# A change to a kernel

A Trainium2 kernel in raw Bass. Each change is traced through the code before it is run; then its result is given, and at the end why.

## The kernel

This version passes the check below. Parts that the changes do not touch are left out, as marked.

~~~python
from contextlib import ExitStack
import numpy as np
# ... lines 3 to 8 stand in the diff
ALU = mybir.AluOpType
ACT = mybir.ActivationFunctionType
AX = mybir.AxisListType
P = 128
D = 128
B = 16
NH, HD = 8, 16
VW = HD + 1
LAYERS = 4
S_IMG, S_TXT = 64, 77
S_ALL = S_IMG + S_TXT
K_JOINT = S_ALL // 2 + 1
IMG_TILES = B * S_IMG // P
TXT_TOKENS = B * S_TXT
TXT_TILES = -(-TXT_TOKENS // P)
TILES = IMG_TILES + TXT_TILES
LAST_ROWS = TXT_TOKENS - (TXT_TILES - 1) * P
COLS = TILES * P
T0 = IMG_TILES * P
FF = 4
E = 16
# ... lines 30 to 35 stand in the diff
EXP_CAP = 30.0
def groups_of(first, count):
    return [(t, min(4, first + count - t)) for t in range(first, first + count, 4)]
TXT_GROUPS = groups_of(IMG_TILES, TXT_TILES)
ALL_GROUPS = groups_of(0, TILES)
NG = len(TXT_GROUPS)
NA = len(ALL_GROUPS)
C_ID, C_CAUSAL, C_JOINT, C_MASKL, C_HEAD, C_POS = 0, 128, 205, 276, 353, 361
# ... lines 44 to 47 left out
V_ALL = 10
# ... lines 49 to 70 left out
def build(nc, a, out):
    ctx = ExitStack()
    with ctx:
        def sb(name, shape, dt=F32):
            return ctx.enter_context(nc.sbuf_tensor(name, shape, dt))
        def sem(name):
            return ctx.enter_context(nc.semaphore(name))
        const = sb("const", [P, C_ALL])
        ident = const[:, C_ID:C_ID + P]
# ... lines 80 to 86 left out
        eps_t = sb("eps_t", [P, TILES])
        half_t = sb("half_t", [P, TILES])
        x_tok = sb("x_tok", [P, TILES, D])
        x_norm = sb("x_norm", [P, TILES, D])
        hT = sb("hT", [P, COLS])
        qT = sb("qT", [P, COLS])
        kT = sb("kT", [P, COLS])
        uT = sb("uT", [P, COLS])
        ctxT = sb("ctxT", [P, COLS])
        stats = sb("stats", [P, TILES, 6])
        mv = sb("mv", [P, TILES, 2])
        wait_carrier = sb("wait_carrier", [1, 1])
# ... lines 99 to 105 stand in the diff
        pad_in = probsT[:].rearrange("p a b k -> p (a b k)")
# ... lines 107 to 157 stand in the diff
        s_masks = sem("s_masks")
        s_dve = sem("s_dve")
        s_act = sem("s_act")
        noise_ready = sem("noise_ready")
        tokw_ready = sem("tokw_ready")
        tok_psum = sem("tok_psum")
# ... lines 164 to 175 left out
        hT_sb = sem("hT_sb")
# ... lines 177 to 179 left out
        bias_added = sem("bias_added")
# ... lines 181 to 194 left out
        w2_psum = sem("w2_psum")
# ... lines 196 to 200 left out
        gates_sb = sem("gates_sb")
        gT_psum = sem("gT_psum")
        gT_sb = sem("gT_sb")
        g_psum, up_psum, gb_psum = sem("g_psum"), sem("up_psum"), sem("gb_psum")
        silu_sb = sem("silu_sb")
        su_sb = sem("su_sb")
        hg_sb = sem("hg_sb")
        d_psum = sem("d_psum")
        oT_sb = sem("oT_sb")
        oT_psum = sem("oT_psum")
        final_sb = sem("final_sb")
# ... lines 212 to 218 left out
        def joint_units():
            units = []
            for b in range(B):
                keys = kview(b % 2, K_JOINT)
                units.append(Unit(S_IMG, S_IMG, b * S_IMG, keys, v_joint[:, b], ident_bf[0:S_IMG, :],
                                  txt_mask[0:S_IMG, 0, 0:S_IMG], (b % 2) * S_IMG, b))
                units.append(Unit(S_TXT, K_JOINT, T0 + b * S_TXT, keys, v_joint[:, b], ident_bf[0:S_TXT, :],
                                  joint_mask[0:S_TXT, :], 2 * S_IMG + (b % 2) * S_TXT, b))
            return units
# ... lines 228 to 230 left out
        def attend_pe(pe, units, at, kexp_at):
            n = len(units)
            for i in range(n + 3):
                if i < n:
# ... lines 235 to 238 left out
                    for half in range(2):
                        s = 2 * (i % 2) + half
                        dst = ps[0:u.nq, s, 0:4 * u.nk]
# ... lines 242 to 248 left out
                if 0 <= i - 1 < n:
                    u, j = units[i - 1], i - 1
                    pe.wait_ge(probs_sb, at(j + 1))
                    if j >= 1:
                        pe.wait_ge(pTa_sb, at(j))
                    for h in range(NH):
                        if h == 4 and j >= 1:
                            pe.wait_ge(pTb_sb, at(j))
# ... lines 257 to 262 left out
                if 0 <= i - 2 < n:
                    u, j = units[i - 2], i - 2
                    pe.wait_ge(pTa_sb, at(j + 1))
                    if j >= 1:
                        pe.wait_ge(ctx_sb, at(j))
                    for h in range(NH):
                        if h == 4:
                            pe.wait_ge(pTb_sb, at(j + 1))
# ... lines 271 to 275 left out
                if i < n:
                    u = units[i]
                    pe.wait_ge(max_sb, at(i + 1))
# ... lines 279 to 284 left out
                            start=False, stop=True, skip_group_check=True)
                    last.then_inc(shifted_psum, 1)
                if 0 <= i - 3 < n:
                    u, j = units[i - 3], i - 3
                    pe.wait_ge(ctx_sb, at(j + 1))
                    if j % 4 == 0 and j >= 4:
# ... lines 291 to 297 stand in the diff
                    u, j = units[i - 1], i - 1
                    act.wait_ge(pTb_psum, at(j + 1))
                    if j >= 2:
                        act.wait_ge(o_psum, at(j - 1))
                    nc.scalar.activation(probsT[0:u.nk, j % 2, 1, 0:4 * u.nq], ps[0:u.nk, 5, 0:4 * u.nq],
                                         ACT.Copy).then_inc(pTb_sb, 1)
                if i < n:
                    u = units[i]
                    act.wait_ge(shifted_psum, at(i + 1))
                    if i >= 2:
                        act.wait_ge(pTb_psum, at(i - 1))
                    nc.scalar.activation(probs[0:u.nq, i % 2, :, 0:4 * u.nk], scores_at(i, u),
                                         ACT.Exp).then_inc(probs_sb, 1)
# ... lines 311 to 316 stand in the diff
                if i < n:
                    u = units[i]
                    dve.wait_ge(scores_psum, at(i + 1))
                    nc.vector.tensor_reduce(
                        neg_max[0:u.nq, i % 2, :].rearrange("p (a h) -> p a h", a=2),
                        scores_at(i, u).rearrange("p a (h k) -> p a h k", h=4),
                        AX.X, ALU.max, negate=True).then_inc(max_sb, 1)
                if 0 <= i - 1 < n:
                    u, j = units[i - 1], i - 1
                    dve.wait_ge(pTa_psum, at(j + 1))
                    if j >= 2:
                        dve.wait_ge(o_psum, at(j - 1))
                    nc.vector.tensor_copy(probsT[0:u.nk, j % 2, 0, 0:4 * u.nq],
                                          ps[0:u.nk, 4, 0:4 * u.nq]).then_inc(pTa_sb, 1)
                if 0 <= i - 2 < n:
                    u, j = units[i - 2], i - 2
                    dve.wait_ge(o_psum, at(j + 1))
                    o = ps[0:u.nq, 6, 0:NH * VW].rearrange("p (h w) -> p h w", h=NH)
                    nc.vector.reciprocal(r_den[0:u.nq, :], o[:, :, HD]).then_inc(rden_sb, 1)
                    dve.wait_ge(rden_sb, at(j + 1))
                    if j >= 2:
                        dve.wait_ge(c_psum, at(j - 1))
                    nc.vector.tensor_tensor(
                        ctx_sb_t[0:u.nq, j % 2, :].rearrange("p (h w) -> p h w", h=NH), o[:, :, 0:HD],
                        r_den[0:u.nq, :].unsqueeze(2).broadcast_to([u.nq, NH, HD]),
                        ALU.mult).then_inc(ctx_sb, 1)
        def spread_keys(slot, nk, parts):
            at, dst = 0, kview(slot, nk)
# ... lines 345 to 350 left out
        def norm_dve(dve, groups, at):
# ... lines 352 to 355 left out
            dve.wait_ge(ln_stats, at.norm())
# ... lines 357 to 361 left out
            for k, (t0, nt) in enumerate(groups):
                dve.wait_ge(ln_rstd, at(k + 1))
# ... lines 364 to 367 left out
        def norm_pool(pool, groups, at):
            for k, (t0, nt) in enumerate(groups):
                s = slice(t0, t0 + nt)
                pool.wait_ge(ln_mv, at(k + 1))
                nc.gpsimd.tensor_tensor(veps[:, s], mv[:, s, 1], eps_t[:, s], ALU.add).then_inc(ln_eps, 1)
                pool.wait_ge(ln_eps, at(k + 1))
                nc.gpsimd.tensor_tensor(rstd[:, s], veps[:, s], half_t[:, s], ALU.pow).then_inc(ln_rstd, 1)
# ... lines 375 to 384 left out
                                        weights, start=True, stop=True)
            return last
        def row_of(r, n, rows=P):
            return r[0:rows].unsqueeze(1).broadcast_to([rows, n, r.shape[1]])
        block = ctx.enter_context(nc.Block())
        @block.sync
# ... lines 391 to 399 stand in the diff
            sp.dma_start(tok_sw[:].rearrange("p m c o -> p (m c o)"), a["tok_sw"]).then_inc(s_tokin, 16)
            sp.dma_start(tok_w3[:], a["tok_w3"]).then_inc(s_tokin, 16)
            sp.dma_start(tok_b[:], a["tok_b"]).then_inc(s_tokin, 16)
            sp.dma_start(patches[:].rearrange("p c t -> p (c t)"), a["patches"]).then_inc(s_tokin, 16)
            sp.dma_start(jrow[:], a["jrow"].broadcast_to([P, JR_ALL])).then_inc(s_joint, 16)
            sp.dma_start(pad_in[PAD_ROW:PAD_ROW + 1, :], a["pad_row"]).then_inc(s_txtin, 16)
            sp.dma_start(pad_col[0:S_TXT, :], a["pad_col"]).then_inc(s_txtin, 16)
# ... lines 407 to 409 left out
            sp.dma_start(x_norm[0:LAST_ROWS, TILES - 1, :], a["pos"][n9:TXT_TOKENS, :]).then_inc(s_pos, 16)
            sp.dma_start(w_qkv_t[:], a["w_qkv"][0:P, :]).then_inc(s_wqkv, 16)
            sp.dma_start(vec[:], a["vec"][0:P, :]).then_inc(s_vec, 16)
            sp.dma_start(row[:], a["row"][0:1, :].broadcast_to([P, 3 * D])).then_inc(s_row, 16)
            sp.dma_start(w_o_t[:], a["w_o"][0:P, :]).then_inc(s_wo, 16)
            sp.dma_start(w_1_t[:], a["w_1"][0:P, :]).then_inc(s_w1, 16)
            sp.dma_start(w_2_t[:].rearrange("p f d -> p (f d)"), a["w_2"][0:P, :]).then_inc(s_w2, 16)
            with sp.Fori(1, LAYERS) as l:
                lo = l * P
                sp.wait_ge(v_psum, l * 4)
                sp.dma_start(w_qkv_t[:], a["w_qkv"][bass.ds(lo, P), :]).then_inc(s_wqkv, 16)
                sp.wait_ge(wo_psum, l * NG)
                sp.dma_start(w_o_t[:], a["w_o"][bass.ds(lo, P), :]).then_inc(s_wo, 16)
                sp.wait_ge(w1_psum, l * (NG * FF))
                sp.dma_start(w_1_t[:], a["w_1"][bass.ds(lo, P), :]).then_inc(s_w1, 16)
                sp.wait_ge(gelu_sb, l * (NG * FF))
                sp.dma_start(vec[:], a["vec"][bass.ds(lo, P), :]).then_inc(s_vec, 16)
                sp.wait_ge(bias_added, l * 2)
                sp.dma_start(row[:], a["row"][bass.ds(l, 1), :].broadcast_to([P, 3 * D])).then_inc(s_row, 16)
# ... lines 429 to 434 stand in the diff
                             x_tok[:, bass.ds(c * CHUNK_TILES, CHUNK_TILES), :]).then_inc(s_out, 16)
            sp.wait_ge(s_out, 16 * CHUNKS)
# ... lines 437 to 455 stand in the diff
                for b in range(B):
                    if b == 0:
                        pool.wait_ge(k_sb, l * NG + NG)
                    if b >= 2:
                        pool.wait_ge(scores_psum, l * B + (b - 1))
                    spread_keys(b % 2, S_TXT, [(T0 + b * S_TXT, S_TXT)])
                    if b == 3:
                        pool.wait_ge(xn_ready, l * (2 * NG) + NG)
                        pool.wait_ge(s_row, l * 16 + 16)
                        nc.gpsimd.tensor_tensor(x_tok[:, IMG_TILES:, :], x_tok[:, IMG_TILES:, :],
                                                row_of(row[:, R_BO:R_BO + D], TXT_TILES),
                                                ALU.add).then_inc(bias_added, 1)
                norm_pool(pool, TXT_GROUPS, lambda k: l * (2 * NG) + NG + k)
                pool.wait_ge(xn_ready, l * (2 * NG) + 2 * NG)
                nc.gpsimd.tensor_tensor(x_tok[:, IMG_TILES:, :], x_tok[:, IMG_TILES:, :],
                                        row_of(row[:, R_B2:R_B2 + D], TXT_TILES),
                                        ALU.add).then_inc(bias_added, 1)
            base = LAYERS * 2 * NG
            norm_pool(pool, TXT_GROUPS, lambda k: base + k)
            norm_pool(pool, ALL_GROUPS, lambda k: base + NG + k)
            for b in range(B):
                if b == 0:
                    pool.wait_ge(k_sb, LAYERS * NG + NA)
                if b >= 2:
                    pool.wait_ge(scores_psum, LAYERS * B + 2 * (b - 1))
                spread_keys(b % 2, K_JOINT, [(b * S_IMG, S_IMG), (T0 + b * S_TXT, K_JOINT - S_IMG)])
                if b == 3:
                    pool.wait_ge(xn_ready, base + NG + NA)
# ... lines 484 to 497 stand in the diff
            act.wait_ge(s_act, 2)
            nc.scalar.activation(noise_root[:], noise_abs[:], ACT.Sqrt).then_inc(noise_ready, 1)
            for c in range(2):
                act.wait_ge(tok_min, c + 1)
                nc.scalar.activation(gelu_t[:, 0, 2 * c, :], gelu_t[:, 0, 2 * c + 1, :],
                                     ACT.Exp).then_inc(tok_exp, 1)
            def text_ctx(g):
                w = 4 * S_TXT
                nc.scalar.activation(ctxT[:, T0 + g * w:T0 + (g + 1) * w], ps[:, 7, 0:w],
                                     ACT.Copy).then_inc(ctxT_sb, 1)
            def joint_ctx(g):
                wi, wt = 2 * S_IMG, 2 * S_TXT
                nc.scalar.activation(ctxT[:, g * wi:(g + 1) * wi], ps[:, 7, 0:wi], ACT.Copy)
                nc.scalar.activation(ctxT[:, T0 + g * wt:T0 + (g + 1) * wt], ps[:, 7, wi:wi + wt],
                                     ACT.Copy).then_inc(ctxT_sb, 1)
            def norm_out(groups, at, banks, gain, shift):
                for k, (t0, nt) in enumerate(groups):
                    act.wait_ge(xT_psum, at(k + 1))
                    dst, src = hT[:, t0 * P:(t0 + nt) * P], ps[:, banks[k], 0:nt * P]
                    if gain is None:
                        ins = nc.scalar.activation(dst, src, ACT.Copy)
                    else:
                        ins = nc.scalar.activation(dst, src, ACT.Identity, bias=shift, scale=gain)
                    ins.then_inc(hT_sb, 1)
            with act.Fori(0, LAYERS) as l:
# ... lines 523 to 525 left out
                for g, (t0, nt) in enumerate(TXT_GROUPS):
                    act.wait_ge(k_psum, l * NG + (g + 1))
                    nc.scalar.activation(kT[:, t0 * P:(t0 + nt) * P], ps[:, (6, 7, 0)[g], 0:nt * P],
                                         ACT.Identity, bias=vec[:, V_BK:V_BK + 1]).then_inc(k_sb, 1)
# ... lines 530 to 532 left out
                for g, (t0, nt) in enumerate(TXT_GROUPS):
                    if g == 2:
                        act.wait_ge(w2_psum, l * NG + 1)
                    for f in range(FF):
                        j = g * FF + f
                        act.wait_ge(w1_psum, l * (NG * FF) + (j + 1))
                        nc.scalar.activation(gelu_t[:, g % 2, f, 0:nt * P], ps[:, (6, 7, 0, 1, 2)[j % 5], 0:nt * P],
                                             ACT.Gelu, bias=vec[:, V_BF + f:V_BF + f + 1]).then_inc(gelu_sb, 1)
            base = LAYERS * 2 * NG
            act.wait_ge(s_joint, 48)
            norm_out(ALL_GROUPS, lambda k: base + k, (0, 1, 2, 3, 4), None, None)
            for g, (t0, nt) in enumerate(ALL_GROUPS):
                act.wait_ge(k_psum, LAYERS * NG + g + 1)
                nc.scalar.activation(kT[:, t0 * P:(t0 + nt) * P], ps[:, 6, 0:nt * P], ACT.Identity,
                                     bias=jvec[:, JV_BK:JV_BK + 1]).then_inc(k_sb, 1)
# ... lines 548 to 576 stand in the diff
            pe.wait_ge(s_const, 16)
            for c in range(2):
                for m in range(2):
                    for h in range(2):
                        last = nc.tensor.matmul(ps[:, 2 * m + c, :], tok_w[:, m, h, :],
# ... lines 582 to 590 left out
            with pe.Fori(0, LAYERS) as l:
                norm_pe(pe, TXT_GROUPS, lambda k: l * (2 * NG) + k, (0, 1, 2))
                pe.wait_ge(s_wqkv, l * 16 + 16)
                for g, (t0, nt) in enumerate(TXT_GROUPS):
                    pe.wait_ge(hT_sb, l * (2 * NG) + (g + 1))
# ... lines 596 to 615 left out
                for g, (t0, nt) in enumerate(TXT_GROUPS):
                    project_tokens(w_o_t[:], ctxT, t0, nt, 3 + g).then_inc(wo_psum, 1)
# ... lines 618 to 632 left out
                def ffn_out(g):
                    t0, nt = TXT_GROUPS[g]
                    pe.wait_ge(gelu_sb, l * (NG * FF) + FF * (g + 1))
# ... lines 636 to 640 left out
                    last.then_inc(w2_psum, 1)
# ... lines 642 to 649 left out
            base = LAYERS * 2 * NG
            norm_pe(pe, ALL_GROUPS, lambda k: base + NG + k, (0, 1, 2, 3, 4))
            pe.wait_ge(s_joint, 48)
            for g, (t0, nt) in enumerate(ALL_GROUPS):
                pe.wait_ge(hT_sb, base + g + 1)
# ... lines 655 to 670 left out
            pe.wait_ge(q_sb, LAYERS * NG + NA)
            pe.wait_ge(k_sb, LAYERS * NG + NA)
            pe.wait_ge(u_sb, NA)
            pe.wait_ge(v_sb, LAYERS * 4 + 4)
            attend_pe(pe, joint_units(), Passed(LAYERS), lambda k: LAYERS * B + k)
            for g, (t0, nt) in enumerate(ALL_GROUPS):
# ... lines 677 to 683 stand in the diff
                                        start=True, stop=True)
            last.then_inc(lg_psum, 1)
# ... lines 686 to 727 stand in the diff
            def link(ins):
                chain[0] += 1
# ... lines 730 to 736 stand in the diff
            nc.vector.tensor_copy(txt_mask[0:PAD_ROW], row_of(const[:, C_CAUSAL:C_CAUSAL + S_TXT], B, PAD_ROW))
            r = slice(PAD_ROW, PAD_ROW + 1)
            nc.vector.tensor_scalar(txt_mask[r].rearrange("p b k -> p (b k)"), pad_in[r, :], 0.0, FAR,
                                    ALU.is_equal, ALU.mult)
            link(nc.vector.tensor_scalar(pad_col1[0:S_TXT, :], pad_col[0:S_TXT, :], 0.0, -1.0,
                                         ALU.is_equal, ALU.mult))
# ... lines 743 to 749 stand in the diff
            link(nc.vector.tensor_tensor(noise[:], noise_root[:], noise_sign[:], ALU.mult))
            for m in range(2):
                for h in range(2):
                    nc.vector.scalar_tensor_tensor(
                        tok_sw[:, m, h, :], tok_sw[:, m, h, :], noise[:, 2 * m + h:2 * m + h + 1],
# ... lines 755 to 760 left out
            nc.vector.tensor_tensor(tok_w[:], tok_w[:], tok_sw[:], ALU.add).then_inc(tokw_ready, 1)
# ... lines 762 to 766 left out
            nc.vector.tensor_tensor(x_tok[0:LAST_ROWS, TILES - 1, :], x_tok[0:LAST_ROWS, TILES - 1, :],
                                    x_norm[0:LAST_ROWS, TILES - 1, :], ALU.add).then_inc(x_upd, 1)
            for c in range(2):
                dve.wait_ge(tok_psum, c + 1)
                nc.vector.tensor_scalar(gelu_t[:, 0, 2 * c + 1, :], ps[:, c, :], tok_bn[:, 0:1], EXP_CAP,
                                        ALU.add, ALU.min).then_inc(tok_min, 1)
            for c in range(2):
# ... lines 774 to 782 left out
                nc.vector.scalar_tensor_tensor(gelu_t[:, 1, c, :], ps[:, 2 + c, :], tok_bn[:, 1:2], t,
                                               ALU.add, ALU.mult).then_inc(tok_mid, 1)
            for c in range(2):
                dve.wait_ge(tok_out, c + 1)
                nc.vector.tensor_tensor(x_tok[:, 4 * c:4 * c + 4, :],
                                        ps[:, 4 + c, :].rearrange("p (t d) -> p t d", t=4),
                                        row_of(pos_b[:], 4), ALU.add).then_inc(img_ready, 1)
# ... lines 790 to 819 left out
            base = LAYERS * 2 * NG
# ... lines 821 to 830 left out
            for g, (t0, nt) in enumerate(ALL_GROUPS):
                dve.wait_ge(q_psum, LAYERS * NG + g + 1)
# ... lines 833 to 835 left out
            for j in range(4):
                dve.wait_ge(v_psum, LAYERS * 4 + j + 1)
                nc.vector.tensor_tensor(
# ... lines 839 to 841 left out
                    .broadcast_to([K_JOINT, 4, NH, HD]), ALU.add).then_inc(v_sb, 1)
            attend_dve(dve, joint_units(), lambda k: LAYERS * B + k)
            for g, (t0, nt) in enumerate(ALL_GROUPS):
                s = slice(t0 * P, (t0 + nt) * P)
                dve.wait_ge(silu_ctx, g + 1)
                dve.wait_ge(u_sb, NA)
                nc.vector.tensor_tensor(uT[:, s], uT[:, s], hT[:, s], ALU.mult).then_inc(gated_sb, 1)
            dve.wait_ge(bias_added, 2 * LAYERS + 1)
            add_back(ALL_GROUPS, x_joint, lambda k: LAYERS * NG + k, wo_psum)
            dve.wait_ge(x_joint, NA)
# ... lines 852 to 860 left out
            for k in range(3):
                last = nc.vector.tensor_tensor(
                    (route, route2, route3)[k][:], row_of(const[:, C_IOTA:C_IOTA + E], TILES),
                    place[:, :, k:k + 1].broadcast_to([P, TILES, E]), ALU.is_equal)
            link(last)
            link(nc.vector.tensor_tensor(route[:], route[:], route2[:], ALU.add))
            link(nc.vector.tensor_tensor(route[:], route[:], route3[:], ALU.add))
            link(nc.vector.tensor_tensor(aff[:], aff[:], route[:], ALU.mult))
# ... lines 869 to 905 stand in the diff
    i, j = np.arange(S_TXT)[:, None], np.arange(S_TXT)[None, :]
    c[:S_TXT, C_CAUSAL:C_CAUSAL + S_TXT] = np.where(j > i, FAR, 0.0)
    i, j = S_IMG + np.arange(S_TXT)[:, None], np.arange(K_JOINT)[None, :]
    c[:S_TXT, C_JOINT:C_JOINT + K_JOINT] = np.where((j <= i) & (i + j <= S_ALL), 0.0, FAR)
    c[:S_TXT, C_MASKL:C_MASKL + S_TXT] = np.eye(S_TXT)
# ... lines 911 to 919 left out
def kernel(**inputs):
# ... lines 921 to 923 left out
    def t(name):
        return f[name]
# ... lines 926 to 930 left out
    tokens = t("x_txt").reshape(TXT_TOKENS)
    layers = range(LAYERS)
    arrays = {
# ... lines 934 to 952 left out
        "vec": np.concatenate([
            np.concatenate([np.stack([t("L0_txt_" + n)[l] for n in ("ln1_g", "ln1_b", "bq", "bk", "ln2_g", "ln2_b")],
                                     axis=1), t("L0_txt_b1")[l].reshape(FF, P).T], axis=1) for l in layers], axis=0),
        "row": np.concatenate([t("L0_txt_bv"), t("L0_txt_bo"), t("L0_txt_b2")], axis=1),
        "jw": np.concatenate([t("L0_attn_w_qkv").T, t("L0_attn_w_u").T, t("L0_attn_w_out").T], axis=1),
# ... lines 958 to 967 stand in the diff
    given, aps = {}, {}
    for name in _NAMES:
        v = np.ascontiguousarray(arrays[name])
        given["in_" + name] = v
        aps[name] = nc.dram_tensor("in_" + name, v.shape, mybir.dt.from_np(v.dtype), kind="ExternalInput").ap()
# ... lines 973 to 976 left out
~~~

## The check

Each version is built for the chip and then run in the instruction-level simulator with its race detector on. The run must end, and the outputs must be finite and agree with the reference within bounds. A version can fail by a data race, a semaphore race, a deadlock, NaN or inf, wrong values, a read of memory that it has not written, or a refusal by the build. The simulator fills memory that was never written with NaN and refuses most reads of bytes that still belong to an earlier tile. The race detector takes semaphore waits and drains, with what follows from them, as order. Queue order serves between TensorE's matmuls and transposes, except in the row-tile case below; on another engine it does not order a compute instruction's write after an earlier compute instruction's read, whatever the distance. It also counts as data races, when nothing orders them, two engines on one PSUM bank and 32-partition quadrant, reads included; two matmuls from different row tiles of one tiling mode into one bank and quadrant; and two Pool instructions in which different Q7 cores both read or both write the same 16 partitions, the cores being counted from each operand's start partition. A wait on an engine's compute instruction covers its earlier compute instructions. Most reads of SBUF or PSUM bytes last written under another tensor's name are refused, padding included.

## Change 1, to the kernel above

~~~diff
--- before.py
+++ after.py
@@ -3,6 +3,7 @@
 import concourse.bass as bass
 from concourse import mybir
 F32 = mybir.dt.float32
+F32R = mybir.dt.float32r
 BF16 = mybir.dt.bfloat16
 I32 = mybir.dt.int32
 U32 = mybir.dt.uint32
@@ -30,6 +31,8 @@
 CHUNK_TILES = 3
 CHUNK = CHUNK_TILES * P
 CHUNKS = TILES // CHUNK_TILES
+EW = 3 * D
+STAGE = 4
 EPS = 1e-5
 FAR = -1e30
 Q_SCALE = 1.0 / np.sqrt(HD)
@@ -99,7 +102,6 @@
         veps = sb("veps", [P, TILES])
         rstd = sb("rstd", [P, TILES])
         k_exp = sb("k_exp", [P, 2, NH * S_TXT])
-        v_txt = sb("v_txt", [P, B, NH, VW])
         v_joint = sb("v_joint", [P, B, NH, VW])
         probs = sb("probs", [P, 2, 2, 4 * S_TXT])
         probsT = sb("probsT", [P, 2, 2, 4 * S_TXT])
@@ -107,51 +109,69 @@
         neg_max = sb("neg_max", [P, 2, NH], BF16)
         r_den = sb("r_den", [P, NH])
         ctx_sb_t = sb("ctx_sb_t", [P, 2, D])
-        gelu_t = sb("gelu_t", [P, 2, FF, 512])
-        w_qkv_t = sb("w_qkv_t", [P, 3 * D])
-        w_o_t = sb("w_o_t", [P, D])
-        w_1_t = sb("w_1_t", [P, FF * D])
-        w_2_t = sb("w_2_t", [P, FF, D])
-        vec = sb("vec", [P, V_ALL])
-        row = sb("row", [P, 3 * D])
         jw = sb("jw", [P, 5 * D])
         jvec = sb("jvec", [P, 3])
         jrow = sb("jrow", [P, JR_ALL])
         idx = sb("idx", [P, TXT_TILES], I32)
-        patches = sb("patches", [P, 2, T0])
-        tok_w = sb("tok_w", [P, 2, 2, D])
-        tok_sw = sb("tok_sw", [P, 2, 2, D])
-        tok_w3 = sb("tok_w3", [P, D])
-        tok_b = sb("tok_b", [P, 4])
-        noise = sb("noise", [P, 6 + 2 * D])
-        noise_abs = sb("noise_abs", [P, 6 + 2 * D])
-        noise_root = sb("noise_root", [P, 6 + 2 * D])
-        noise_sign = sb("noise_sign", [P, 6 + 2 * D])
-        tok_bn = sb("tok_bn", [P, 2])
-        pos_b = sb("pos_b", [P, D])
-        w_gu = sb("w_gu", [P, E + 1, 2 * D])
-        w_dn = sb("w_dn", [P, E + 1, D])
         w_gate = sb("w_gate", [P, E])
-        select = sb("select", [P, E, P])
-        aff = sb("aff", [P, TILES, E])
-        route = sb("route", [P, TILES, E])
-        route2 = sb("route2", [P, TILES, E])
-        route3 = sb("route3", [P, TILES, E])
+        select = sb("select", [P, E, P], F32R)
+        gateT = sb("gateT", [P, COLS], F32R)
         top8 = sb("top8", [P, TILES, 8])
         place = sb("place", [P, TILES, 8], U32)
         gsum = sb("gsum", [P, TILES])
-        gateT = sb("gateT", [P, COLS])
+        oT_t = sb("oT_t", [P, CHUNK])
         slots = qT[:].rearrange("p (k s t) -> p k s t", k=3, s=2)
         silu_t, su_t, hg_t = slots[:, 0], slots[:, 1], slots[:, 2]
-        oT_t = sb("oT_t", [P, CHUNK])
+        def after_keys(k):
+            n = TILES * E
+            return kT[:, k * n:(k + 1) * n].rearrange("p (t e) -> p t e", t=TILES)
+        aff, route, route2, route3 = (after_keys(k) for k in range(4))
+        with ExitStack() as early:
+            def sbe(name, shape, dt=F32):
+                return early.enter_context(nc.sbuf_tensor(name, shape, dt))
+            v_txt = sbe("v_txt", [P, B, NH, VW])
+            gelu_t = sbe("gelu_t", [P, 2, FF, 512])
+            w_qkv_t = sbe("w_qkv_t", [P, 3 * D])
+            w_o_t = sbe("w_o_t", [P, D])
+            w_1_t = sbe("w_1_t", [P, FF * D])
+            w_2_t = sbe("w_2_t", [P, FF, D])
+            vec = sbe("vec", [P, V_ALL])
+            row = sbe("row", [P, 3 * D])
+            patches = sbe("patches", [P, 2, T0])
+            tok_w = sbe("tok_w", [P, 2, 2, D])
+            tok_sw = sbe("tok_sw", [P, 2, 2, D])
+            tok_w3 = sbe("tok_w3", [P, D])
+            tok_b = sbe("tok_b", [P, 4])
+            noise = sbe("noise", [P, 6 + 2 * D])
+            noise_abs = sbe("noise_abs", [P, 6 + 2 * D])
+            noise_root = sbe("noise_root", [P, 6 + 2 * D])
+            noise_sign = sbe("noise_sign", [P, 6 + 2 * D])
+            tok_bn = sbe("tok_bn", [P, 2])
+            pos_b = sbe("pos_b", [P, D])
+        w_stage = sb("w_stage", [P, STAGE, EW])
+        w_hi = sb("w_hi", [P, E + 1, EW], F32R)
+        w_lo = sb("w_lo", [P, E + 1, EW], F32R)
+        h_hi = sb("h_hi", [P, COLS], F32R)
+        h_lo = sb("h_lo", [P, COLS], F32R)
+        hg_hi = sb("hg_hi", [P, 2, CHUNK], F32R)
+        hg_lo = sb("hg_lo", [P, 2, CHUNK], F32R)
+        gates = sb("gates", [P, TILES, 2 * E], F32R)
         ps = ctx.enter_context(nc.psum_tensor("ps", [P, 8, 512], F32))
         s_const = sem("s_const")
         s_tokin = sem("s_tokin")
+        s_idx = sem("s_idx")
         s_txtin = sem("s_txtin")
         s_pos = sem("s_pos")
         s_gather = sem("s_gather")
         s_joint = sem("s_joint")
-        s_moe = sem("s_moe")
+        s_gate = sem("s_gate")
+        s_expert = [sem(f"s_expert{k}") for k in range(STAGE)]
+        whi_sb = sem("whi_sb")
+        wlo_sb = sem("wlo_sb")
+        hhi_sb = sem("hhi_sb")
+        hlo_sb = sem("hlo_sb")
+        hghi_sb = sem("hghi_sb")
+        hglo_sb = sem("hglo_sb")
         s_wqkv, s_wo, s_w1, s_w2 = sem("s_wqkv"), sem("s_wo"), sem("s_w1"), sem("s_w2")
         s_vec, s_row = sem("s_vec"), sem("s_row")
         s_zero = sem("s_zero")
@@ -291,7 +311,7 @@
                         pe.wait_ge(ctxT_sb, at.group(j // 4))
                     nc.tensor.transpose(ps[:, 7, u.c_off:u.c_off + u.nq], ctx_sb_t[0:u.nq, j % 2, :],
                                         ident[0:u.nq, 0:u.nq]).then_inc(c_psum, 1)
-        def attend_act(act, units, at, evict_ctx):
+        def attend_act(act, units, at, evict_ctx, beside=lambda i: None):
             n = len(units)
             for i in range(n + 3):
                 if 0 <= i - 1 < n:
@@ -311,6 +331,7 @@
                 if 0 <= i - 3 < n and (i - 3) % 4 == 3:
                     act.wait_ge(c_psum, at(i - 2))
                     evict_ctx((i - 3) // 4)
+                beside(i)
         def attend_dve(dve, units, at):
             n = len(units)
             for i in range(n + 2):
@@ -391,9 +412,9 @@
         def _(sp):
             sp.dma_start(const[:], a["const"]).then_inc(s_const, 16)
             sp.dma_start(idx[:, 0:TXT_TILES - 1],
-                         a["tokens"]).then_inc(s_txtin, 16)
+                         a["tokens"]).then_inc(s_idx, 16)
             sp.dma_start(idx[0:LAST_ROWS, TXT_TILES - 1:TXT_TILES],
-                         a["tokens_end"]).then_inc(s_txtin, 16)
+                         a["tokens_end"]).then_inc(s_idx, 16)
             sp.dma_start(noise[:, 0:6], a["noise_cols"]).then_inc(s_tokin, 16)
             sp.dma_start(noise[:, 6:6 + 2 * D], a["noise_rows"].broadcast_to([P, 2 * D])).then_inc(s_tokin, 16)
             sp.dma_start(tok_w[:].rearrange("p m c o -> p (m c o)"), a["tok_w"]).then_inc(s_tokin, 16)
@@ -429,6 +450,14 @@
                 sp.wait_ge(w2_psum, l * NG)
                 sp.dma_start(w_2_t[:].rearrange("p f d -> p (f d)"), a["w_2"][bass.ds(lo, P), :]
                              ).then_inc(s_w2, 16)
+            sp.wait_ge(w2_psum, LAYERS * NG)
+            sp.wait_ge(bias_added, LAYERS * 2)
+            for e in range(E + 1):
+                if e >= STAGE:
+                    sp.wait_ge(wlo_sb, e - STAGE + 1)
+                    sp.wait_ge(whi_sb, e - STAGE + 1)
+                sp.dma_start(w_stage[:, e % STAGE, :], a["w_exp"][e * P:(e + 1) * P, :]
+                             ).then_inc(s_expert[e % STAGE], 16)
             with sp.Fori(0, CHUNKS) as c:
                 sp.wait_ge(final_sb, c + 2)
                 sp.dma_start(out[bass.ds(c * CHUNK, CHUNK), :].rearrange("(t p) d -> p t d", p=P),
@@ -437,19 +466,20 @@
         @block.gpsimd
         def _(pool):
             nc.gpsimd.memset(x_tok[:, TILES - 1, :], 0.0).then_inc(s_zero, 1)
-            nc.gpsimd.memset(ctxT[:, T0 + TXT_TOKENS:COLS], 0.0).then_inc(s_zero, 1)
-            nc.gpsimd.memset(eps_t[:], EPS).then_inc(s_zero, 1)
-            nc.gpsimd.memset(half_t[:], -0.5).then_inc(s_zero, 1)
-            nc.gpsimd.memset(v_joint[:], 1.0).then_inc(s_zero, 1)
-            nc.gpsimd.memset(gateT[:], 0.0).then_inc(s_zero, 1)
-            pool.wait_ge(s_txtin, 64)
-            pool.wait_ge(s_zero, 6)
+            pool.wait_ge(s_idx, 32)
+            pool.wait_ge(s_zero, 1)
             for t in range(TXT_TILES):
                 rows = P if t < TXT_TILES - 1 else LAST_ROWS
                 pool.indirect_dma_start(
                     out=x_tok[0:rows, IMG_TILES + t, :], out_offset=None, in_=a["item_emb"],
                     in_offset=bass.IndirectOffsetOnAxis(ap=idx[0:rows, t:t + 1], axis=0)
                 ).then_inc(s_gather, 16)
+            nc.gpsimd.memset(ctxT[:, T0 + TXT_TOKENS:COLS], 0.0).then_inc(s_zero, 1)
+            nc.gpsimd.memset(eps_t[:], EPS).then_inc(s_zero, 1)
+            nc.gpsimd.memset(half_t[:], -0.5).then_inc(s_zero, 1)
+            nc.gpsimd.memset(v_joint[:], 1.0).then_inc(s_zero, 1)
+            nc.gpsimd.memset(gateT[:].bitcast(F32), 0.0).then_inc(s_zero, 1)
+            pool.wait_ge(s_zero, 6)
             pool.wait_ge(s_const, 16)
             with pool.Fori(0, LAYERS) as l:
                 norm_pool(pool, TXT_GROUPS, lambda k: l * (2 * NG) + k)
@@ -484,14 +514,29 @@
                     pool.wait_ge(s_joint, 48)
                     nc.gpsimd.tensor_tensor(x_tok[:], x_tok[:], row_of(jrow[:, JR_BO:JR_BO + D], TILES),
                                             ALU.add).then_inc(bias_added, 1)
+                for e in range(max(b - 2, 0), b - 1 if b < B - 1 else E + 1):
+                    pool.wait_ge(whi_sb, e + 1)
+                    nc.gpsimd.tensor_tensor(w_lo[:, e, :], w_stage[:, e % STAGE, :], w_hi[:, e, :].bitcast(F32),
+                                            ALU.subtract).then_inc(wlo_sb, 1)
             norm_pool(pool, ALL_GROUPS, lambda k: base + NG + NA + k)
+            for g, (t0, nt) in enumerate(ALL_GROUPS):
+                s = slice(t0 * P, (t0 + nt) * P)
+                pool.wait_ge(hhi_sb, g + 1)
+                nc.gpsimd.tensor_tensor(h_lo[:, s], hT[:, s], h_hi[:, s].bitcast(F32),
+                                        ALU.subtract).then_inc(hlo_sb, 1)
+            n = 2 * (E + 1)
+            with pool.Fori(0, CHUNKS // 2) as c:
+                for p in range(n):
+                    pool.wait_ge(hghi_sb, c * n + (p + 1))
+                    if p >= 2:
+                        pool.wait_ge(d_psum, c * n + (p - 1))
+                    nc.gpsimd.tensor_tensor(hg_lo[:, p % 2, :], hg_t[:, p % 2, :], hg_hi[:, p % 2, :].bitcast(F32),
+                                            ALU.subtract).then_inc(hglo_sb, 1)
         @block.scalar
         def _(act):
             act.dma_start(jw[:], a["jw"]).then_inc(s_joint, 16)
             act.dma_start(jvec[:], a["jvec"]).then_inc(s_joint, 16)
-            act.dma_start(w_gu[:].rearrange("p e f -> p (e f)"), a["w_gu"]).then_inc(s_moe, 16)
-            act.dma_start(w_dn[:].rearrange("p e f -> p (e f)"), a["w_dn"]).then_inc(s_moe, 16)
-            act.dma_start(w_gate[:], a["w_gate"]).then_inc(s_moe, 16)
+            act.dma_start(w_gate[:], a["w_gate"]).then_inc(s_gate, 16)
             act.wait_ge(s_tokin, 16 * 7)
             nc.scalar.activation(noise_abs[:], noise[:], ACT.Abs).then_inc(s_act, 1)
             nc.scalar.activation(noise_sign[:], noise[:], ACT.Sign).then_inc(s_act, 1)
@@ -548,29 +593,49 @@
                 act.wait_ge(u_psum, g + 1)
                 nc.scalar.activation(uT[:, t0 * P:(t0 + nt) * P], ps[:, 7, 0:nt * P], ACT.Identity,
                                      bias=jvec[:, JV_BU:JV_BU + 1]).then_inc(u_sb, 1)
-            attend_act(act, joint_units(), lambda k: LAYERS * B + k, joint_ctx)
+            def split_weights(i):
+                if i >= 2 and i % 2 == 0:
+                    for e in range(i // 2 - 1, i // 2 + (i == 2 * B)):
+                        act.wait_ge(s_expert[e % STAGE], 16 * (e // STAGE + 1))
+                        nc.scalar.activation(w_hi[:, e, :], w_stage[:, e % STAGE, :], ACT.Copy).then_inc(whi_sb, 1)
+            attend_act(act, joint_units(), lambda k: LAYERS * B + k, joint_ctx, split_weights)
             act.wait_ge(ctxT_sb, LAYERS * 4 + 8)
             for g, (t0, nt) in enumerate(ALL_GROUPS):
                 nc.scalar.activation(hT[:, t0 * P:(t0 + nt) * P], ctxT[:, t0 * P:(t0 + nt) * P],
                                      ACT.Silu).then_inc(silu_ctx, 1)
             norm_out(ALL_GROUPS, lambda k: base + NA + k, (0, 1, 2, 3, 4), None, None)
+            for g, (t0, nt) in enumerate(ALL_GROUPS):
+                s = slice(t0 * P, (t0 + nt) * P)
+                act.wait_ge(hT_sb, base + NA + g + 1)
+                nc.scalar.activation(h_hi[:, s], hT[:, s], ACT.Copy).then_inc(hhi_sb, 1)
             act.wait_ge(lg_psum, 1)
-            nc.scalar.activation(aff[:].rearrange("p t e -> p (t e)"), ps[:, 5, 0:TILES * E],
+            nc.scalar.activation(kT[:, 0:TILES * E], ps[:, 5, 0:TILES * E],
                                  ACT.Sigmoid).then_inc(aff_sb, 1)
             for g, (t0, nt) in enumerate(ALL_GROUPS):
                 act.wait_ge(gT_psum, g + 1)
-                nc.scalar.activation(gateT[0:E, t0 * P:(t0 + nt) * P], ps[0:E, (6, 7, 0, 1, 2)[g], 0:nt * P],
+                nc.scalar.activation(gateT[0:2 * E, t0 * P:(t0 + nt) * P], ps[0:2 * E, (6, 7, 0, 1, 2)[g], 0:nt * P],
                                      ACT.Copy).then_inc(gT_sb, 1)
-            n = E + 1
-            with act.Fori(0, CHUNKS) as c:
-                for e in range(n):
-                    act.wait_ge(g_psum, c * n + (e + 1))
-                    if e >= 2:
-                        act.wait_ge(su_sb, c * n + (e - 1))
-                    nc.scalar.activation(silu_t[:, e % 2, :], ps[:, e % 2, 0:CHUNK],
-                                         ACT.Silu).then_inc(silu_sb, 1)
-                act.wait_ge(d_psum, c * n + n)
-                nc.scalar.activation(oT_t[:], ps[:, 6, 0:CHUNK], ACT.Copy).then_inc(oT_sb, 1)
+            n = 2 * (E + 1)
+            with act.Fori(0, CHUNKS // 2) as c:
+                for p in range(n + 5):
+                    if p < n:
+                        act.wait_ge(g_psum, c * n + (p + 1))
+                        if p >= 2:
+                            act.wait_ge(su_sb, c * n + (p - 1))
+                        nc.scalar.activation(silu_t[:, p % 2, :], ps[:, p % 2, 0:CHUNK],
+                                             ACT.Silu).then_inc(silu_sb, 1)
+                    if 0 <= p - 1 < n:
+                        j = p - 1
+                        act.wait_ge(hg_sb, c * n + (j + 1))
+                        if j >= 2:
+                            act.wait_ge(d_psum, c * n + (j - 1))
+                        nc.scalar.activation(hg_hi[:, j % 2, :], hg_t[:, j % 2, :], ACT.Copy).then_inc(hghi_sb, 1)
+                    if p >= 4 and (p - 4) % (E + 1) == E:
+                        k = (p - 4) // (E + 1)
+                        act.wait_ge(d_psum, c * n + (k + 1) * (E + 1))
+                        if k == 1:
+                            act.wait_ge(oT_psum, c * 2 + 1)
+                        nc.scalar.activation(oT_t[:], ps[:, 6 + k, 0:CHUNK], ACT.Copy).then_inc(oT_sb, 1)
         @block.tensor
         def _(pe):
             pe.wait_ge(tokw_ready, 1)
@@ -677,7 +742,7 @@
                 pe.wait_ge(gated_sb, g + 1)
                 project_tokens(jw[:, 4 * D:5 * D], uT, t0, nt, 3 + g).then_inc(wo_psum, 1)
             norm_pe(pe, ALL_GROUPS, lambda k: base + NG + NA + k, (0, 1, 2, 3, 4))
-            pe.wait_ge(s_moe, 48)
+            pe.wait_ge(s_gate, 16)
             pe.wait_ge(hT_sb, base + 2 * NA)
             for t in range(TILES):
                 last = nc.tensor.matmul(ps[:, 5, t * E:(t + 1) * E], hT[:, t * P:(t + 1) * P], w_gate[:],
@@ -686,42 +751,50 @@
             pe.wait_ge(gates_sb, 1)
             for g, (t0, nt) in enumerate(ALL_GROUPS):
                 for t in range(t0, t0 + nt):
-                    last = nc.tensor.transpose(ps[0:E, (6, 7, 0, 1, 2)[g], (t - t0) * P:(t - t0 + 1) * P],
-                                               aff[:, t, :], ident)
+                    last = nc.tensor.transpose(ps[0:2 * E, (6, 7, 0, 1, 2)[g], (t - t0) * P:(t - t0 + 1) * P],
+                                               gates[:, t, :].bitcast(F32), ident)
                 last.then_inc(gT_psum, 1)
             pe.wait_ge(gT_sb, NA)
-            n = E + 1
-            with pe.Fori(0, CHUNKS) as c:
-                tok = bass.ds(c * CHUNK, CHUNK)
-                def down(e):
-                    if e < E:
-                        pe.wait_ge(hg_sb, c * E + (e + 1))
-                    else:
-                        pe.wait_ge(su_sb, c * n + n)
-                    nc.tensor.matmul(ps[:, 6, 0:CHUNK], w_dn[:, e, :], hg_t[:, e % 2, :],
-                                     start=(e == 0), stop=(e == E)).then_inc(d_psum, 1)
-                for e in range(n):
-                    if e >= 2:
-                        pe.wait_ge(silu_sb, c * n + (e - 1))
-                    nc.tensor.matmul(ps[:, e % 2, 0:CHUNK], w_gu[:, e, 0:D], hT[:, tok],
-                                     start=True, stop=True).then_inc(g_psum, 1)
-                    if e >= 2:
-                        pe.wait_ge(su_sb, c * n + (e - 1))
-                    nc.tensor.matmul(ps[:, 2 + e % 2, 0:CHUNK], w_gu[:, e, D:2 * D], hT[:, tok],
-                                     start=True, stop=True).then_inc(up_psum, 1)
-                    if e < E:
-                        if e >= 2:
-                            pe.wait_ge(hg_sb, c * E + (e - 1))
-                        nc.tensor.matmul(ps[:, 4 + e % 2, 0:CHUNK], select[:, e, :], gateT[:, tok],
-                                         start=True, stop=True).then_inc(gb_psum, 1)
-                    if e >= 1:
-                        down(e - 1)
-                down(E)
-                pe.wait_ge(final_sb, c + 1)
-                pe.wait_ge(oT_sb, c + 1)
-                for t in range(CHUNK_TILES):
-                    last = nc.tensor.transpose(ps[:, 7, t * P:(t + 1) * P], oT_t[:, t * P:(t + 1) * P], ident)
-                last.then_inc(oT_psum, 1)
+            pe.wait_ge(hlo_sb, NA)
+            pe.wait_ge(wlo_sb, E + 1)
+            n = 2 * (E + 1)
+            def split_product(dst, w, e, x_hi, x_lo, start=True, stop=True):
+                nc.tensor.matmul(dst, w_lo[:, e, w * D:(w + 1) * D], x_hi, start=start, stop=False)
+                nc.tensor.matmul(dst, w_hi[:, e, w * D:(w + 1) * D], x_hi, start=False, stop=False)
+                return nc.tensor.matmul(dst, w_hi[:, e, w * D:(w + 1) * D], x_lo, start=False, stop=stop)
+            with pe.Fori(0, CHUNKS // 2) as c:
+                for p in range(n + 4):
+                    k, e = divmod(p, E + 1)
+                    if p < n:
+                        tok = bass.ds(c * (2 * CHUNK) + k * CHUNK, CHUNK)
+                        if p >= 2:
+                            pe.wait_ge(silu_sb, c * n + (p - 1))
+                        split_product(ps[:, p % 2, 0:CHUNK], 0, e, h_hi[:, tok], h_lo[:, tok]
+                                      ).then_inc(g_psum, 1)
+                        if p >= 2:
+                            pe.wait_ge(su_sb, c * n + (p - 1))
+                        split_product(ps[:, 2 + p % 2, 0:CHUNK], 1, e, h_hi[:, tok], h_lo[:, tok]
+                                      ).then_inc(up_psum, 1)
+                        if e < E:
+                            if p >= 2:
+                                pe.wait_ge(hg_sb, c * n + (p - 1))
+                            nc.tensor.matmul(ps[:, 4 + p % 2, 0:CHUNK], select[:, e, :], gateT[:, tok],
+                                             start=True, stop=True).then_inc(gb_psum, 1)
+                    if 0 <= p - 2 < n:
+                        j = p - 2
+                        kj, ej = divmod(j, E + 1)
+                        pe.wait_ge(hglo_sb, c * n + (j + 1))
+                        if ej == 0 and kj == 0:
+                            pe.wait_ge(final_sb, c * 2 + 1)
+                        split_product(ps[:, 6 + kj, 0:CHUNK], 2, ej, hg_hi[:, j % 2, :], hg_lo[:, j % 2, :],
+                                      start=(ej == 0), stop=(ej == E)).then_inc(d_psum, 1)
+                    if p >= 3 and (p - 3) % (E + 1) == E:
+                        kj = (p - 3) // (E + 1)
+                        pe.wait_ge(oT_sb, c * 2 + (kj + 1))
+                        for t in range(CHUNK_TILES):
+                            last = nc.tensor.transpose(ps[:, 6 + kj, t * P:(t + 1) * P],
+                                                       oT_t[:, t * P:(t + 1) * P], ident)
+                        last.then_inc(oT_psum, 1)
         @block.vector
         def _(dve):
             chain = [0]
@@ -730,7 +803,7 @@
                 ins.then_inc(s_dve, 1)
                 dve.wait_ge(s_dve, chain[0])
             dve.wait_ge(s_const, 16)
-            dve.wait_ge(s_txtin, 64)
+            dve.wait_ge(s_txtin, 32)
             nc.vector.tensor_copy(ident_bf[:], ident)
             nc.vector.tensor_copy(mask_l_bf[:], const[:, C_MASKL:C_MASKL + S_TXT])
             nc.vector.tensor_copy(joint_mask[:], const[:, C_JOINT:C_JOINT + K_JOINT])
@@ -743,7 +816,8 @@
             nc.vector.tensor_scalar(
                 v_txt[0:S_TXT, :, :, HD], pad_col1[0:S_TXT, :].unsqueeze(2).broadcast_to([S_TXT, B, NH]),
                 1.0, None, ALU.add)
-            nc.vector.tensor_copy(select[:], ident[:, 0:E].unsqueeze(2).broadcast_to([P, E, P])
+            link(nc.vector.tensor_tensor(gsum[:, 0:E], ident[:, 0:E], ident[:, E:2 * E], ALU.add))
+            nc.vector.tensor_copy(select[:], gsum[:, 0:E].unsqueeze(2).broadcast_to([P, E, P])
                                   ).then_inc(s_masks, 1)
             dve.wait_ge(noise_ready, 1)
             dve.wait_ge(s_tokin, 16 * 7)
@@ -869,37 +943,43 @@
             link(nc.vector.tensor_reduce(gsum[:], aff[:], AX.X, ALU.add))
             link(nc.vector.tensor_scalar(gsum[:], gsum[:], 1e-9, None, ALU.add))
             link(nc.vector.reciprocal(veps[:], gsum[:]))
-            nc.vector.tensor_tensor(aff[:], aff[:], veps[:].unsqueeze(2).broadcast_to([P, TILES, E]),
-                                    ALU.mult).then_inc(gates_sb, 1)
+            link(nc.vector.tensor_tensor(aff[:], aff[:], veps[:].unsqueeze(2).broadcast_to([P, TILES, E]), ALU.mult))
+            link(nc.vector.tensor_copy(gates[:, :, 0:E], aff[:]))
+            nc.vector.tensor_tensor(gates[:, :, E:2 * E], aff[:], gates[:, :, 0:E].bitcast(F32),
+                                    ALU.subtract).then_inc(gates_sb, 1)
             nc.vector.memset(wait_carrier[:], 0.0).then_inc(final_sb, 1)
-            n = E + 1
-            with dve.Fori(0, CHUNKS) as c:
-                def silu_up(e):
-                    if e == E:
-                        dve.wait_ge(d_psum, c * n + (e - 1))
-                    dve.wait_ge(up_psum, c * n + (e + 1))
-                    dve.wait_ge(silu_sb, c * n + (e + 1))
-                    dst = hg_t if e == E else su_t
-                    return nc.vector.tensor_tensor(dst[:, e % 2, :], silu_t[:, e % 2, :],
-                                                   ps[:, 2 + e % 2, 0:CHUNK], ALU.mult)
-                silu_up(0).then_inc(su_sb, 1)
-                for e in range(E):
-                    if e + 1 < E:
-                        silu_up(e + 1).then_inc(su_sb, 1)
-                    if e >= 2:
-                        dve.wait_ge(d_psum, c * n + (e - 1))
-                    dve.wait_ge(gb_psum, c * E + (e + 1))
-                    dve.wait_ge(su_sb, c * n + (e + 1))
-                    nc.vector.tensor_tensor(hg_t[:, e % 2, :], su_t[:, e % 2, :], ps[:, 4 + e % 2, 0:CHUNK],
-                                            ALU.mult).then_inc(hg_sb, 1)
-                silu_up(E).then_inc(su_sb, 1)
-                dve.wait_ge(oT_psum, c + 1)
-                xs = x_tok[:, bass.ds(c * CHUNK_TILES, CHUNK_TILES), :]
-                nc.vector.tensor_tensor(xs, xs, ps[:, 7, 0:CHUNK].rearrange("p (t d) -> p t d", t=CHUNK_TILES),
-                                        ALU.add).then_inc(final_sb, 1)
+            n = 2 * (E + 1)
+            with dve.Fori(0, CHUNKS // 2) as c:
+                for p in range(n + 4):
+                    if p < n:
+                        dve.wait_ge(up_psum, c * n + (p + 1))
+                        dve.wait_ge(silu_sb, c * n + (p + 1))
+                        shared = p % (E + 1) == E
+                        if shared:
+                            dve.wait_ge(hglo_sb, c * n + (p - 1))
+                        ins = nc.vector.tensor_tensor((hg_t if shared else su_t)[:, p % 2, :], silu_t[:, p % 2, :],
+                                                      ps[:, 2 + p % 2, 0:CHUNK], ALU.mult)
+                        ins.then_inc(su_sb, 1)
+                        if shared:
+                            dve.wait_ge(su_sb, c * n + (p + 1))
+                            nc.vector.memset(wait_carrier[:], 0.0).then_inc(hg_sb, 1)
+                        else:
+                            dve.wait_ge(gb_psum, c * (2 * E) + (p - p // (E + 1) + 1))
+                            dve.wait_ge(su_sb, c * n + (p + 1))
+                            if p >= 2:
+                                dve.wait_ge(hglo_sb, c * n + (p - 1))
+                            nc.vector.tensor_tensor(hg_t[:, p % 2, :], su_t[:, p % 2, :],
+                                                    ps[:, 4 + p % 2, 0:CHUNK], ALU.mult).then_inc(hg_sb, 1)
+                    if p >= 3 and (p - 3) % (E + 1) == E:
+                        k = (p - 3) // (E + 1)
+                        dve.wait_ge(oT_psum, c * 2 + (k + 1))
+                        xs = x_tok[:, bass.ds(c * (2 * CHUNK_TILES) + k * CHUNK_TILES, CHUNK_TILES), :]
+                        nc.vector.tensor_tensor(
+                            xs, xs, ps[:, 6 + k, 0:CHUNK].rearrange("p (t d) -> p t d", t=CHUNK_TILES),
+                            ALU.add).then_inc(final_sb, 1)
 _NAMES = ["const", "tokens", "tokens_end", "noise_cols", "noise_rows", "tok_w", "tok_sw", "tok_w3", "tok_b", "patches",
           "pad_row", "pad_col", "pos", "item_emb", "w_qkv", "w_o", "w_1", "w_2", "vec", "row", "jw", "jvec",
-          "jrow", "w_gu", "w_dn", "w_gate"]
+          "jrow", "w_exp", "w_gate"]
 def constants():
     c = np.zeros((P, C_ALL), np.float32)
     c[:, C_ID:C_ID + P] = np.eye(P)
@@ -958,10 +1038,11 @@
         "jvec": np.stack([t("L0_attn_b_qkv")[0:D], t("L0_attn_b_qkv")[D:2 * D], t("L0_attn_b_u")], axis=1),
         "jrow": np.concatenate([t("L0_attn_b_qkv")[2 * D:], t("L0_attn_b_out"), t("L0_tok_W3_b"), t("L0_txt_lnf_g"),
                                 t("L0_txt_lnf_b"), t("L0_ffn_expert_bias")])[None, :],
-        "w_gu": np.concatenate([t("L0_ffn_expert_gate_up").transpose(2, 0, 1),
-                                t("L0_ffn_shared_gate_up").T[:, None, :]], axis=1).reshape(P, (E + 1) * 2 * D),
-        "w_dn": np.concatenate([t("L0_ffn_expert_down").transpose(2, 0, 1),
-                                t("L0_ffn_shared_down").T[:, None, :]], axis=1).reshape(P, (E + 1) * D),
+        "w_exp": np.concatenate([
+            np.concatenate([t("L0_ffn_expert_gate_up").transpose(0, 2, 1), t("L0_ffn_expert_down").transpose(0, 2, 1)],
+                           axis=2),
+            np.concatenate([t("L0_ffn_shared_gate_up").T, t("L0_ffn_shared_down").T], axis=1)[None]],
+            axis=0).reshape((E + 1) * P, EW),
         "w_gate": t("L0_ffn_gate_w").T,
     }
     nc = _bacc.Bacc("TRN2", target_bir_lowering=False, num_devices=1)
~~~

### Trace

1. The hunks, in order.
 - `F32R`, `EW` = 384 and `STAGE` = 4 are added.
 - SBUF: early tensors move to an inner `ExitStack`. `aff`/`route*` become views of `kT`. `w_stage`, `w_hi`, `w_lo`, `h_hi`, `h_lo`, `hg_hi`, `hg_lo` and `gates` are new, and `select`/`gateT` become F32R.
 - Semaphores `s_idx`, `s_gate`, `s_expert[4]`, `whi_sb`, `wlo_sb`, `hhi_sb`, `hlo_sb`, `hghi_sb` and `hglo_sb` are new; `s_moe` goes.
 - `attend_act` gains `beside`.
 - SP streams 17 expert slabs. Pool reorders its memsets and adds `w_lo`, `h_lo` and `hg_lo`. ACT adds `w_hi`, `h_hi` and `hg_hi`.
 - The MoE loop handles two chunks per trip on PE, ACT, DVE and Pool, with down projections in banks 6 and 7.
 - `select` is built from a sum of identities, gates are split into hi/lo, and `w_exp` replaces `w_gu`/`w_dn`.

2. Space. The early block sums to about 50336 bytes. The later block is 6144 + 26112 + 26112 + 18432 + 6144 + 2304 = 85248. Formerly early + `w_gu` + `w_dn` + four route tensors took about 81056, so growth is near 4 KiB. With persistent tensors near 120 KB the total is about 206000, roughly 7 KB under the 208 KiB that the Trainium skill's SBUF page gives as usable. Some widths are left out. No overflow is shown.

3. Do the overlaid bytes still have readers? `w_stage` covers `v_txt`; `w_hi` reaches over `gelu_t`, the weights and `vec`; `w_lo` covers `row` and the token-phase tensors. SP first runs `sp.wait_ge(w2_psum, LAYERS * NG)` and `sp.wait_ge(bias_added, LAYERS * 2)`. The last `w2_psum` covers all text PE reads and, through its inputs, the ACT and DVE work. `bias_added` = 8 covers Pool's reads of `row`. ACT and Pool write only after `s_expert` and `whi_sb`, so the waits order the overlay.

4. Startup. Two DMAs raise `s_idx` to 32, and the pad DMAs raise `s_txtin` to 32. Memset 1 precedes the gathers through `s_zero` 1, and five later memsets bring 6. The counts agree. `gateT` is zeroed in full before ACT writes rows 0 to 31.

5. Weight split, first trips. `split_weights` gives e = 0 at i = 2, e = 1 at i = 4, e = 14 at i = 30, and e = 15, 16 at i = 32. Pool takes e = 0 at b = 2, e = 12 at b = 14, and e = 13..16 at b = 15. Could Pool's wait block key spreading? At b = 3 it wants `whi_sb` 2, from ACT i = 4, whose unit 4 uses the keys of b = 2, already spread. At b = 15 it wants e = 13, 14 from ACT i = 28 and 30; unit 30 uses keys of b = 15, also spread. DMA 16 needs `wlo_sb` 13, finished at b = 14. That chain moves, and each `s_expert` slot is refilled only after ACT passed its earlier wait.

6. Hidden states: `hT_sb` reaches base + 2·NA, where base + NA + g + 1 matches `norm_out`'s group g. Pool's `h_lo` follows `hhi_sb`. The `kT` view `aff` is written by the sigmoid after `lg_psum`, hence after attention has consumed the spread keys.

7. Gates. `select` has ones at rows e and e + 16, while the transposed gates give hi in rows 0..15 and lo in 16..31, so the matmul sums both. DVE links the hi write before reading it. The shapes [32, P] fit each transpose output.

8. MoE trip c = 0, E + 1 = 17, n = 34. For p = 0 and 1, PE computes gate, up and broadcast into banks 0/1, 2/3 and 4/5. At p = 2 it waits `silu_sb` 1, `su_sb` 1 and `hg_sb` 1, then for j = 0 `hglo_sb` 1. ACT makes `hg_hi` for j = 0 in its p = 1 block, which needs `g_psum` 2, already posted by PE p = 1. Pool then gives `hglo_sb` 1. The early pipeline advances.

9. Middle trip, PE p = 18. Down j = 16 has `ej == E`, and `d_psum` reaches 17. It needs `hglo_sb` 17: ACT produces that in p = 17 after `g_psum` 18, and PE posted 18 in its p = 17. This advances too.

10. PE p = 19. `split_product(ps[:, p % 2, ...])` brings `g_psum` to 20, since p = 0..19 makes twenty increments. Down j = 17 goes to bank 7 after `hglo_sb` 18; ACT's p = 18 supplies its hi part after `g_psum` 19. Next, `if p >= 3 and (p - 3) % (E + 1) == E` holds: 16 % 17 = 16. So kj = 0 and PE runs `pe.wait_ge(oT_sb, c * 2 + (kj + 1))`, threshold 1.

11. Which ACT trip gives `oT_sb` 1? Its guard is `(p - 4) % (E + 1) == E`, first true at p = 20. Does that trip depend on something PE has not issued? It opens with `if p < n:` and `act.wait_ge(g_psum, c * n + (p + 1))`, which is 20 < 34 and threshold 21. The copy to `oT_t` stands at the end of the same trip. The 21st `g_psum` increment belongs to PE p = 20, behind the wait of step 10.

12. Can another increment break the circle? `oT_sb` is raised only by that ACT copy. `g_psum` is raised only by the gate products; no other printed line raises either one. The engine streams are in order, and the Trainium skill's PSUM page states strict FIFO for the ScalarE queue; PE's look-ahead described by its TensorE page concerns LDWEIGHTS and leaves matmuls in program order, so the p = 20 matmul cannot pass the wait. PE holds `g_psum` at 20 while ACT needs 21, and ACT holds `oT_sb` at 0 while PE needs 1. DVE p = 19 also stops, on `oT_psum` 1.

13. Remaining places. Bank 6 and 7 reuse at c = 1 is covered by `final_sb` 3. `oT_t` reuse at k = 1 is covered by `oT_psum`, and at the next c by `d_psum`, which covers earlier PE transposes. ACT's second copy is at p = 37, past n, so it has no `g_psum` wait; only k = 0 forms the cycle.

14. Forecast. The overlay and the split arithmetic hold on the printed lines. The circular wait at PE p = 19 and ACT p = 20 arises in the first trip on every schedule. The run is expected to stop there, before any output store of the MoE result.

Verdict before the run: it deadlocks (chance of passing: 3 in 100).

### Result

The version failed with a data race.

~~~text
RaceCondition: Single-core race (core 0)
WRITE(w_hi) without proper synchronization with prior op READ(w_hi) which is Pool instruction #210, but this WRITE is only synchronized with Pool instructions through #206.
Prior Instruction I-467 :  PL TensorTensor wait:S[whi_sb]>=17 out=[dt.float32r@w_lo_set+6144:[[6528, 128], [1, 384]]] in=[dt.float32@w_stage_set:[[1536, 128], [1, 384]], dt.float32@w_hi_set+6144:[[6528, 128], [1, 384]]] op=AluOpType.subtract  update:S[wlo_sb]++1
Current Instruction I-1200 : ACT Activation wait:S[s_expert0]>=80 out=[dt.float32r@w_hi_set+6144:[[6528, 128], [1, 384]]] in=[dt.float32@w_stage_set:[[1536, 128], [1, 384]], 0, 1, 0] func=ActivationFunctionType.Copy  update:S[whi_sb]++1
~~~

## Trying a fix

The message names a Pool read and a later ACT write of `w_hi+6144`, which is slab 16 (16 × 384). Pool's read waits `whi_sb` 17; the write waits `s_expert0` 80 = 16 × (16 // 4 + 1). `attend_act` calls `beside(i)` for i = 0..34 because n = 32. `split_weights` yields slabs 15 and 16 at i = 32, but `if i >= 2 and i % 2 == 0:` also admits i = 34, whose range(16, 17) writes slab 16 again. Nothing orders that write after Pool's read. Step 5 stopped at i = 32. The guard needs an upper end; another wait would keep a useless write and an eighteenth `whi_sb`. Separately, steps 10 to 12 correctly found a circle: ACT's `oT_t` copy must stand at p = 19 and 36, as on PE.

~~~diff
--- before.py
+++ after.py
@@ -595,5 +595,5 @@
                                      bias=jvec[:, JV_BU:JV_BU + 1]).then_inc(u_sb, 1)
             def split_weights(i):
-                if i >= 2 and i % 2 == 0:
+                if 2 <= i <= 2 * B and i % 2 == 0:
                     for e in range(i // 2 - 1, i // 2 + (i == 2 * B)):
                         act.wait_ge(s_expert[e % STAGE], 16 * (e // STAGE + 1))
@@ -631,6 +631,6 @@
                             act.wait_ge(d_psum, c * n + (j - 1))
                         nc.scalar.activation(hg_hi[:, j % 2, :], hg_t[:, j % 2, :], ACT.Copy).then_inc(hghi_sb, 1)
-                    if p >= 4 and (p - 4) % (E + 1) == E:
-                        k = (p - 4) // (E + 1)
+                    if p >= 3 and (p - 3) % (E + 1) == E:
+                        k = (p - 3) // (E + 1)
                         act.wait_ge(d_psum, c * n + (k + 1) * (E + 1))
                         if k == 1:
~~~

Each slab is now split once and `whi_sb` ends at 17. ACT's p = 19 needs `g_psum` 20, posted by PE before its `oT_sb` wait, and `d_psum` 17 from PE p = 18; p = 36 needs `d_psum` 34 from PE p = 35. Both copies therefore precede their transposes, and the counts are unchanged. The MoE loop has not run before, so a hidden race or a value error of the split products remains the risk. Chance of passing: 80 in 100.

The patched version passed the check.

The run confirms that the race is gone and that the expert loop ends; it was not repeated on a chip. This cures the fault and gives up nothing: only a repeated copy is dropped. The two hunks passed together, so neither is proven alone, and the circle was recounted, never observed. "must stand at p = 19 and 36" is too strong: moving PE's transposes one trip later would also break the circle, and by step 13 the second copy was not part of it. "The guard needs an upper end" is too strong as well: without `+ (i == 2 * B)`, the even i from 2 to 34 would split slabs 0 to 16 once each.

## Why change 1 failed

The check takes semaphore waits and drains, with what follows from them, as order. The count `s_expert0` 80 follows SP's wait for `wlo_sb` 13, so it orders the copy after Pool's subtraction for slab 12 but not after the one for slab 16. Before the change `attend_act` had no callback, and its printed stages bound their unit index by `n`. By the code the repeated copy stores the same values from a slot that no later DMA refills, so a chip would likely get the same `w_lo`. The circular wait would stop a chip too.

The trace in hindsight. Step 5 went wrong: it ends its list of slabs at i = 32, though `attend_act` makes two more calls, the last of them even. It checked Pool's waits at b = 3 and b = 15 but not the total of `whi_sb` increments.

Steps 10 to 12 recount correctly. Step 9 credits `hglo_sb` 17 to ACT, whose copy raises `hghi_sb`; Pool raises `hglo_sb` after it. The cycle that steps 10 to 12 find is a second fault, which the failing run did not reach; the patched version does not have it. Step 14 erred in ranking it first, since the double split lies in the attention phase, ahead of the expert loop. Its statement that the split arithmetic holds carries over the oversight of step 5 if it means the slab counts.

Step 3 is slightly incomplete: by its byte order, `w_hi` also overlaps the end of `v_txt` and the start of `row`. The quoted waits cover both.

To carry over. When work is hung on a software-pipelined loop through a callback, evaluate its index range at every drain trip up to the loop's real end, and compare the total increments with the consumer's last threshold. A special case that adds the last item early can repeat it on a later trip.
